# A change to a kernel

A Trainium2 kernel in raw Bass. Each change is traced through the code before it is run; then its result is given, and at the end why.

## The inputs

From the reference program:

~~~python
kernel_name = 'mk_gnn_ffn_d1_gnn_r32_29fac0'
~~~

The reference program's inputs, by name, type and shape:

~~~text
x: float32 [3125, 256]
src: int32 [50000]
dst: int32 [50000]
edge_weight: float32 [50000]
L0_gnn_W: float32 [256, 256]
L0_gnn_b: float32 [256]
L0_ffn_sW1: float32 [256, 256]
L0_ffn_sb1: float32 [256]
L0_ffn_sW2: float32 [256, 128]
L0_ffn_sb2: float32 [128]
L0_ffn_sW3: float32 [128, 256]
L0_ffn_sb3: float32 [256]
L0_ffn_eW1: float32 [4, 256, 128]
L0_ffn_eb1: float32 [4, 128]
L0_ffn_eW2: float32 [4, 128, 64]
L0_ffn_eb2: float32 [4, 64]
L0_ffn_eW3: float32 [4, 64, 256]
L0_ffn_eb3: float32 [4, 256]
L0_ffn_gW: float32 [256, 4]
L0_ffn_gb: float32 [4]
~~~

## The kernel

This version passes the check below. Parts that the changes do not touch are left out, as marked.

~~~python
from collections import namedtuple
from contextlib import ExitStack
import concourse.bass as bass
from concourse import mybir
P = 128
F32 = mybir.dt.float32
I32 = mybir.dt.int32
ALU = mybir.AluOpType
ACT = mybir.ActivationFunctionType
AX_X = mybir.AxisListType.X
LN_EPS = 1e-5
N_NODES, N_EDGES, D = 3125, 50000, 256
KD = D // P
N_TILES = -(-N_NODES // P)
TAIL = N_NODES - (N_TILES - 1) * P
PAIR = 2 * P
# ... lines 17 to 19 left out
COLS = 392
# ... lines 21 to 29 left out
BATCH = 12
QUADS = 3
N_BATCHES = -(-G_CHUNKS // BATCH)
BASES = 4 * N_BATCHES
BELOW = MARGIN
REACH = STEP * (BATCH - 1) + 2 * MARGIN + STEP
RAW_BATCHES = 2
RING = 3
KEEP = 6
ROW_SLOTS = RING * BATCH
WIN = 5
HI = N_TILES
GROUP = 4
BLOCK = 16
STEPS_A, STEPS_B, LOOK = 7, 8, 12
THRESH = STEPS_A * STEPS_B
# ... lines 46 to 52 stand in the diff
REC0 = [sum(LOADED[:v]) for v in range(len(DENSE))]
N_WINDOWS = sum(LOADED)
LAST_PAD = N_NODES - 1 + WIN
CHECK0 = G_NODES // STEP - 5
N_CHECK = N_CHUNKS - CHECK0
assert N_EDGES == N_NODES * P // STEP and max(WINDOWS) < THRESH
def chunk_at(b, pos):
    order = [TRIPLE * g + i for i in range(TRIPLE) for g in range(4)]
    order = [j for j in order if b * BATCH + j < G_CHUNKS]
    return order[pos]
def batch_size(b):
    return min(BATCH, G_CHUNKS - b * BATCH)
def quad(b, i):
    return [(pos, chunk_at(b, pos)) for pos in range(batch_size(b)) if chunk_at(b, pos) % TRIPLE == i]
def batches_of(u):
    lo, hi = u.tile * P, u.tile * P + u.tok
    step = STEP * BATCH
# ... lines 70 to 75 stand in the diff
def block_of(v, g):
    return [(w, t0 // BLOCK) for w, t0, _ in BLOCKS].index((v, g * GROUP // BLOCK))
# ... lines 78 to 88 stand in the diff
        pieces += [("mult", v, h) for h in range(HI)]
    names = ("lin", "turn", "l1a", "l1b", "l1c", "l2", "tgt", "spr", "l3")
    waiting = {"G": list(GATHERED), "D": list(DENSE)}
    open_units, merged = [], []
    def put(engine, at, *item):
        orders[engine].append((at, len(orders[engine]), item))
    def after(item, plus=0.0):
        return done[item] + plus if item in done else 1e9
    def batch_ready(b):
        t = gather[b]
        if b > 0:
            t = max(t, after(("batch", b - 1), 0.9))
# ... lines 101 to 103 left out
    def data_ready(u):
        if u.kind == "G":
            return after(("batch", batches_of(u)[-1]), 0.9)
# ... lines 107 to 110 left out
    def step_ready(name, u):
        q = units.index(u)
        before = units[q - 1] if q else None
        def free(step, plus):
            return after((step, before), plus) if before else 0.0
        return {"lin": lambda: max(after(("merge", u), 0.9) if u.kind == "G" else 0.0, free("lin", 0.8)),
                "turn": lambda: max(after(("lin", u), 3.6), free("tgt", 0.6)),
                "l1a": lambda: max(after(("turn", u), 0.8), free("l2", 1.3)),
                "l1b": lambda: 0.0,
                "l1c": lambda: after(("l1a", u), 1.0),
                "l2": lambda: after(("l1c", u), 1.0),
                "tgt": lambda: after(("l1a", u), 5.0),
                "spr": lambda: max(after(("tgt", u), 0.6), free("l3", 0.8)),
                "l3": lambda: max(after(("spr", u), 1.0), after(("l2", u), 1.9))}[name]()
    def piece_ready(item):
# ... lines 126 to 132 stand in the diff
        if h:
            return 0.0
        t = after(("build", max(k for k, (w, g) in enumerate(GROUPS) if w == v)), 1.0)
        return max(t, after(("lin", DENSE[v - 1]))) if v else t
    def cost(item):
        name = item[0]
        if name in ("batch", "build"):
            return 1.65 if name == "batch" else 1.13
        u = DENSE[item[1]] if name == "mult" else item[1]
        half = u.tok / PAIR
# ... lines 143 to 145 left out
    while batches or pieces or open_units or waiting["G"] or waiting["D"]:
        ready = []
        if batches:
            ready.append((batch_ready(*batches[0]), 0, ("batch",) + batches[0]))
        for rank, (u, left) in enumerate(open_units):
            ready.append((step_ready(left[0], u), 2 + rank, (left[0], u)))
        if len(open_units) < 2:
            for u in [waiting[kind][0] for kind in "DG" if waiting[kind]]:
                ready.append((start_ready(u), 1, ("merge" if u.kind == "G" else "lin", u)))
        if pieces:
            ready.append((piece_ready(pieces[0]), 9, pieces[0]))
        now = max(now, min(r[0] for r in ready))
        _, _, item = min((r for r in ready if r[0] <= now), key=lambda r: (r[1], r[0]))
        name, of = item[0], item[1]
        if name == "batch":
            batches.pop(0)
        elif name in ("build", "mult"):
            pieces.pop(0)
        elif of not in units:
            units.append(of)
            waiting[of.kind].pop(0)
            open_units.append((of, list(names if name == "merge" else names[1:])))
        else:
            left = next(l for u, l in open_units if u == of)
            left.pop(0)
            open_units = [(u, l) for u, l in open_units if l]
        begin, now = now, now + cost(item)
        done[item] = now
        put("pe", begin, *item)
        if name == "batch":
            b = of
            put("dve", max(after(("batch", b - RING), 0.05) if b >= RING else 0.0, begin - 6.0),
                "select", b)
            put("dve", max([begin - 5.0] + ([done[("merge", u)] + 0.05 for u in users_of(b - KEEP)]
                                            if b >= KEEP else [])), "place", b)
            put("act", now + 0.1, "windows", b)
        elif name == "build":
            v, g = GROUPS[of]
            if g * GROUP % BLOCK == 0:
                put("dve", max(0.0, begin - 5.5), "records", block_of(v, g))
# ... lines 186 to 191 stand in the diff
        elif name == "merge":
            put("act", now + 0.1, "sums", of)
        elif name == "lin":
            put("dve", begin - 2.0, "bias", of)
            put("dve", now + 0.1, "residual", of)
            put("act", now + 1.7, "std", of)
            put("dve", now + 2.2, "norm", of)
        elif name == "turn":
            put("act", now + 0.1, "xt", of)
        elif name == "l1a":
            put("dve", begin + 0.5, "route", of)
            put("act", begin + 1.2, "ex", of)
            put("dve", begin + 2.6, "rank", of)
            put("act", now + 0.1, "h1a", of)
            put("act", max(now + 0.2, begin + 3.6), "gex", of)
            put("dve", max(now + 0.3, begin + 4.6), "mix", of)
        elif name == "l1b":
            put("act", max(now + 0.1, done[("l1a", of)] + 0.9), "h1b", of)
        elif name == "l1c":
            put("act", max(now + 0.1, done[("l1a", of)] + 1.5), "h1", of)
        elif name == "l2":
            put("act", now + 0.1, "h2", of)
        elif name == "tgt":
            put("dve", now + 0.1, "turned", of)
        elif name == "spr":
            put("dve", max(now + 0.1, done[("l2", of)] + 1.0), "weigh", of)
        elif name == "l3":
# ... lines 219 to 224 stand in the diff
          ew1, b1, sw2, ew2, b2, sw3, ew3, b3, gate_w, gate_b, out, force_general=False):
    table = nc.dram_tensor("normalised_rows", [N_NODES, D], F32)
    assert len(UNITS) == len(GATHERED) + len(DENSE)
    assert any(unit.tok == PAIR for unit in UNITS[:UNITS.index(DENSE[-1])])
    with ExitStack() as ctx:
        def sb(name, shape, dt=F32):
            return ctx.enter_context(nc.sbuf_tensor(name, shape, dt))
        def bank(name):
# ... lines 233 to 235 left out
        x_sb = sb("x_sb", [P, N_TILES, D])
        xn_all = sb("xn_all", [P, N_TILES, D])
# ... lines 238 to 248 left out
        src_first = sb("src_first", [P, RAW_BATCHES * BATCH], I32)
        src_all = sb("src_all", [P, COLS], I32)
        dst_i = sb("dst_i", [P, COLS], I32)
# ... lines 252 to 254 left out
        w_all = sb("w_all", [P, COLS])
        starts = sb("starts", [P, COLS])
        rel = sb("rel", [P, BASES, TRIPLE])
        posn = sb("posn", [P, N_BATCHES])
        batch_at = sb("batch_at", [P, N_BATCHES])
        in_window = sb("in_window", [P, 1])
        slots = sb("slots", [P, SLOT])
        faults = sb("faults", [P, 8])
        fault = sb("fault", [P, 1])
        worst = sb("worst", [1, 1])
# ... lines 265 to 270 stand in the diff
        rows = sb("rows", [P, ROW_SLOTS, D])
        select = sb("select", [P, RING, BATCH, SLOT])
        windows = sb("windows", [P, KEEP, D])
        place = sb("place", [P, KEEP, REACH])
        records = sb("records", [P, N_WINDOWS + GROUP, 3], I32)
        hi_i = sb("hi_i", [P, N_WINDOWS], I32)
        lo_i = sb("lo_i", [P, N_WINDOWS], I32)
        hi_f = sb("hi_f", [P, N_WINDOWS])
        lo_f = sb("lo_f", [P, N_WINDOWS])
        wn_f = sb("wn_f", [P, N_WINDOWS])
        low_1h = sb("low_1h", [P, RING, GROUP, P])
        high_1h = sb("high_1h", [P, RING, GROUP, HI])
        node_1h = sb("node_1h", [P, RING, GROUP, WIN])
        high_node = sb("high_node", [P, RING, GROUP, HI, WIN])
        dense = sb("dense", [P, HI, max(WINDOWS) * WIN])
# ... lines 286 to 292 stand in the diff
        top_row = sb("top_row", [P, P])
        ones = sb("ones", [P, P])
        before = sb("before", [P, E, E])
        owner = sb("owner", [P, 2, P])
        gnn_wt_sb = sb("gnn_wt_sb", [P, KD, D])
        gnn_b_sb = sb("gnn_b_sb", [P, D])
        sw1_sb = sb("sw1_sb", [P, KD, D])
        ew1_sb = sb("ew1_sb", [P, KD, E, P])
# ... lines 301 to 304 left out
        sw3_sb = sb("sw3_sb", [P, D])
        ew3_sb = sb("ew3_sb", [P, 2, D])
        b3_sb = sb("b3_sb", [P, D])
        gate_w_sb = sb("gate_w_sb", [P, KD, E])
        gate_b_sb = sb("gate_b_sb", [P, E])
        sums = [sb(f"sums{k}", [P, KD, PAIR]) for k in range(2)]
        u = WorkingSet()
        u.x1 = [sb(f"x1_{k}", [P, 2, D]) for k in range(2)]
# ... lines 313 to 316 left out
        u.xn = sb("xn", [P, 2, D])
        u.xt = sb("xt", [P, KD, PAIR])
# ... lines 319 to 335 left out
        u.mix_t = sb("mix_t", [P, PAIR])
        u.h1 = sb("h1", [P, H1, PAIR])
        u.h2 = sb("h2", [P, 3, PAIR])
        u.y = sb("y", [P, 2, D])
# ... lines 340 to 345 left out
        window_ps = bank("window_ps")
# ... lines 347 to 351 left out
        u.hid_ps = [bank(f"hid{k}_ps") for k in range(2)]
# ... lines 353 to 356 left out
        groups = [(4 * g, 4) for g in range(6)] + [(N_TILES - 1, 1)]
        s_x = [sem(f"s_x{g}") for g in range(len(groups))]
# ... lines 359 to 376 left out
        s_normed_v = sem("s_normed_v")
# ... lines 378 to 383 left out
        s_row_normed_v = sem("s_row_normed_v")
# ... lines 385 to 391 left out
        s_smaller_n = sem("s_smaller_n")
        s_counted = sem("s_counted")
        s_begin = sem("s_begin")
# ... lines 395 to 400 left out
        s_table = sem("s_table")
# ... lines 402 to 406 left out
        s_windows = sem("s_windows")
        s_merged = sem("s_merged")
        s_records = [sem(f"s_records{i}") for i in range(len(BLOCKS))]
# ... lines 410 to 423 left out
            "ahead tied tied_before glow gex order rank kept ktotal kinv mix mix_turned mixt "
            "h1a h1b h1 l2 h2 spread mixed end y").split()
        s = {n: sem("ffn_" + n) for n in steps_of_unit}
        s_l1 = [sem(f"s_l1_{k}") for k in range(3)]
        s_held = {n: sem(f"s_held_{n}") for n in ("pool", "pe", "dve")}
        s_gen_rows = [sem(f"s_gen_rows{j}") for j in range(GEN)]
        s_gen_idx = sem("s_gen_idx")
        s_gen_rel = sem("s_gen_rel")
# ... lines 432 to 439 stand in the diff
            return [min(unit.tok - t * P, P) for t in range(unit.T)]
        def stores_of(unit):
            return 1 if unit.tok % P == 0 else 2
        def stores_before(n):
            return sum(stores_of(unit) for unit in UNITS[:n])
        def gathered_before(n):
            return sum(unit.kind == "G" for unit in UNITS[:n])
        def rows_wait(b, i):
            return 16 * sum(len(quad(c, i)) for c in range(b % RING, b + 1, RING))
        @block.sync
        def _(sp):
            sp.dma_start(src_first[:, :], src[:, 0:RAW_BATCHES * BATCH]).then_inc(s_first_src, 16)
            sp.dma_start(dst_i[:, CHECK0:N_CHUNKS - 1], dst[:, CHECK0:N_CHUNKS - 1]).then_inc(s_dense_edges, 16)
            for g, (t0, n) in enumerate(groups):
                if n == 4:
                    sp.dma_start(x_sb[:, t0:t0 + n, :],
                                 x[t0 * P:(t0 + n) * P, :].rearrange("(t p) d -> p t d", p=P)
                                 ).then_inc(s_x[g], 16)
                    if g == 3:
                        sp.dma_start(dst_i[:, 0:CHECK0], dst[:, 0:CHECK0]).then_inc(s_edges, 16)
                else:
                    sp.wait_ge(s_pad, 1)
                    sp.dma_start(x_sb[0:TAIL, t0, :], x[t0 * P:N_NODES, :]).then_inc(s_x[g], 16)
            sp.dma_start(nxt_i[:, 0:N_CHECK - 1], nxt[:, CHECK0:N_CHUNKS - 1]).then_inc(s_nxt, 16)
            sp.dma_start(src_all[:, 0:N_CHUNKS - 1], src).then_inc(s_src, 16)
            sp.dma_start(w_all[:, 0:N_CHUNKS - 1], wgt).then_inc(s_wgt, 16)
            def load(dst_ap, src_ap):
                sp.dma_start(dst_ap, src_ap).then_inc(s_w, 16)
            def load_records(i):
                v, t0, n = BLOCKS[i]
                if t0 == 0:
                    sp.wait_ge(s_begin_i, v + 1)
                with sp.Fori(0, n, GROUP) as t:
                    _, begins = nc.values_load_multi_w_load_instructions(
                        begin_i[0:1, v, bass.ds(t + t0, GROUP)], engines=[sp.engine], min_val=0,
                        max_val=N_EDGES - P, skip_runtime_bounds_check_because=
                        "VectorE takes the minimum with the last begin, and counts are not negative")
                    for k, at in enumerate(begins):
                        sp.dma_start(records[:, bass.ds(t + (REC0[v] + t0 + k), 1), :].rearrange(
                            "p t c -> p (t c)"), rec[bass.ds(at, P), :]).then_inc(s_records[i], 16)
            def load_weights():
                sp.wait_ge(s_pad, 2)
                load(gnn_b_sb[:, :], gnn_b.to_broadcast([P, D]))
# ... lines 483 to 493 left out
                load(b3_sb[0:E + 1, :], b3)
            def store(n):
                unit = UNITS[n]
                sp.wait_ge(s["y"], n + 1)
                whole, at = unit.tok // P, unit.tile * P
                sp.dma_start(out[at:at + whole * P, :].rearrange("(t p) d -> p t d", p=P),
                             u.y[:, 0:whole, :]).then_inc(s_out, 16)
                if whole < unit.T:
# ... lines 502 to 510 stand in the diff
                    stored += 1
            for n in range(stored, len(UNITS)):
                store(n)
            sp.wait_ge(s_out, 16 * stores_before(len(UNITS)))
            for i in range(len(BLOCKS)):
                sp.wait_ge(s_records[i], 16 * BLOCKS[i][2])
        @block.gpsimd
        def _(pool):
            pool.iota(starts[:, :], pattern=[[STEP, COLS]], base=-MARGIN, channel_multiplier=0,
# ... lines 520 to 538 left out
            for b in range(RAW_BATCHES):
                for i in range(QUADS):
                    for pos, j in quad(b, i):
                        c = b * BATCH + j
                        pool.indirect_dma_start(
                            rows[:, b * BATCH + pos, :], None, x[:, :],
# ... lines 545 to 547 left out
            pool.wait_ge(s_table, 16 * len(groups))
            pool.wait_ge(s_flag, 1)
            with pool.If(pool.value_load(flag[0:1, 0:1], min_val=0, max_val=1)):
                for b in range(RAW_BATCHES, N_BATCHES):
                    for i in range(QUADS):
                        slot = b % RING * QUADS + i
                        if b >= RING:
                            pool.wait_ge(s_used[slot], b // RING)
                        for pos, j in quad(b, i):
                            c = b * BATCH + j
                            pool.indirect_dma_start(
                                rows[:, b % RING * BATCH + pos, :], None, table[:, :],
                                bass.IndirectOffsetOnAxis(ap=src_all[:, c:c + 1], axis=0)
# ... lines 561 to 567 stand in the diff
                    for j in range(GEN):
                        pool.indirect_dma_start(
                            rows[:, j, :], None, table[:, :],
                            bass.IndirectOffsetOnAxis(ap=src_now[:, j:j + 1], axis=0)
                        ).then_inc(s_gen_rows[j], 16)
        @block.scalar
        def _(act):
            last_chunk = slice(N_CHUNKS - 1, N_CHUNKS)
            act.wait_ge(s_pad, 1)
            act.dma_start(dst_i[0:TAIL_EDGES, last_chunk], dst_tail).then_inc(s_dense_edges, 16)
            act.dma_start(nxt_i[0:TAIL_EDGES, N_CHECK - 1:N_CHECK], nxt_tail).then_inc(s_nxt, 16)
            act.dma_start(w_all[0:TAIL_EDGES, last_chunk], wgt_tail).then_inc(s_wgt, 16)
            act.dma_start(src_all[0:TAIL_EDGES, last_chunk], src_tail).then_inc(s_src, 16)
# ... lines 581 to 587 stand in the diff
                else:
                    act.dma_start(table[t0 * P:N_NODES, :], xn_all[0:TAIL, t0, :]).then_inc(s_table, 16)
            def normalise_rows(b):
                c = slice(b * BATCH, (b + 1) * BATCH)
                act.wait_ge(s_row_var, b + 1)
# ... lines 593 to 599 stand in the diff
            for g, (t0, n) in enumerate(groups):
                r = P if n == 4 else TAIL
                act.wait_ge(s_var0, g + 1)
                act.activation(std0[0:r, t0:t0 + n], mv0[0:r, t0:t0 + n, 1], ACT.Sqrt,
                               bias=eps[0:r, :]).then_inc(s_std0, 1)
                if g:
                    store_table(g - 1)
                act.wait_ge(s_shift0, g + 1)
                for t in range(t0, t0 + ACT_TILES[g]):
# ... lines 609 to 611 left out
            store_table(len(groups) - 1)
            for b in range(RAW_BATCHES):
                normalise_rows(b)
            def copy_windows(b):
                full = P if batch_size(b) == BATCH else SLOT * len(quad(b, 0))
# ... lines 617 to 619 left out
                act.activation(windows[0:full, b % KEEP, :], window_ps[0:full, 0:D],
                               ACT.Copy).then_inc(s_windows, 1)
# ... lines 622 to 632 left out
            def copy_sums(n):
                unit = UNITS[n]
                if unit.kind == "G":
# ... lines 636 to 664 left out
            def relu1(q, k):
# ... lines 666 to 669 left out
                for m in (2 * k, 2 * k + 1):
                    last = act.activation(u.h1[:, m, 0:tok],
                                          by_half(u.hid_ps[k % 2])[:, m % 2, 0:tok],
                                          ACT.Relu, bias=b1_sb[:, m:m + 1])
                last.then_inc(s[("h1a", "h1b", "h1")[k]], 1)
            def relu2(q):
# ... lines 676 to 679 left out
                act.activation(u.h2[:, 0, 0:tok], u.hid_ps[1][:, 0:tok], ACT.Relu,
                               bias=b2_sb[:, 0:1])
                for k in range(2):
                    last = act.activation(u.h2[:, 1 + k, 0:tok],
                                          by_half(u.hid_ps[0])[:, k, 0:tok],
# ... lines 685 to 687 left out
            with act.If(act.value_load(flag[0:1, 0:1], min_val=0, max_val=1)):
                for name, what in ORDER["act"]:
                    q = UNITS.index(what) if what in UNITS else what
# ... lines 691 to 706 left out
                    else:
                        relu1(q, ("h1a", "h1b", "h1").index(name))
# ... lines 709 to 711 left out
                    copy_turned(q)
                    gates_exp(q)
                    relu1(q, 0)
                    weights_exp(q)
                    relu1(q, 1)
                    relu1(q, 2)
                    relu2(q)
        @block.tensor
# ... lines 720 to 726 stand in the diff
            pe.wait_ge(s_edge, 1)
            pe.matmul(u.tok_ps[:, 0:BASES], top_row[:, :],
                      dst_f[:, 0:BASES * TRIPLE:TRIPLE], start=True, stop=True)
            for g in range(4):
                last = pe.matmul(u.mid_ps[SLOT * g:SLOT * (g + 1), 0:N_BATCHES], top_row[:, 0:SLOT],
                                 dst_f[:, TRIPLE * g:BASES * TRIPLE:BATCH], start=True, stop=True)
            last.then_inc(s_base, 1)
# ... lines 734 to 749 stand in the diff
                    for pos, j in quad(b, i):
                        g = j // TRIPLE
                        final = b * BATCH + j + 1 == G_CHUNKS or i == TRIPLE - 1
                        last = pe.matmul(window_ps[SLOT * g:SLOT * (g + 1), 0:D],
                                         select[:, b % RING, j, :],
                                         rows[:, b % RING * BATCH + pos, :], start=(i == 0), stop=final)
                    last.then_inc(s_used[b % RING * QUADS + i], 1)
            def merge(n):
                unit = UNITS[n]
                mine = batches_of(unit)
                pe.wait_ge(s_windows, mine[-1] + 1)
# ... lines 761 to 764 left out
                for b in mine:
                    full = P if batch_size(b) == BATCH else SLOT * len(quad(b, 0))
                    at = STEP * BATCH * b - BELOW
                    lo, hi = max(lo_node, at), min(lo_node + unit.tok, at + REACH)
                    for k in range(KD):
                        last = pe.matmul(
                            gathered_ps[:, k * PAIR + lo - lo_node:k * PAIR + hi - lo_node],
# ... lines 772 to 787 left out
            def multiply(v, h):
                if h == 0:
                    pe.wait_ge(s_build_copied, sum(w <= v for w, _ in GROUPS))
                    if v:
                        pe.wait_ge(s_copied["D"], v)
                tok = DENSE[v].tok
                for k in range(KD):
                    last = pe.matmul(dense_ps[:, k * PAIR:k * PAIR + tok],
# ... lines 796 to 800 left out
            def linear(q, ready, count):
# ... lines 802 to 804 left out
                pe.wait_ge(ready, count)
                if q:
                    pe.wait_ge(s["x1"], q)
                for t, r in enumerate(rows_of(unit)):
                    for k in range(KD):
                        last = pe.matmul(gathered_ps[0:r, t * D:(t + 1) * D],
# ... lines 811 to 813 left out
            def turn(q):
# ... lines 815 to 817 left out
                for t in range(UNITS[q].T):
                    for k in range(KD):
                        last = pe.transpose(u.mid_ps[:, k * PAIR + t * P:k * PAIR + (t + 1) * P],
# ... lines 821 to 830 left out
            def layer1(q, b):
# ... lines 832 to 836 left out
                for m in (2 * b, 2 * b + 1):
                    for k in range(KD):
                        w = sw1_sb[:, k, m * P:(m + 1) * P] if m < 2 else ew1_sb[:, k, m - 2, :]
                        last = pe.matmul(by_half(u.hid_ps[b % 2])[:, m % 2, 0:tok],
# ... lines 841 to 843 left out
            def layer2(q):
                tok = UNITS[q].tok
                pe.wait_ge(s["h1"], q + 1)
                for k in range(KD):
                    pe.matmul(u.hid_ps[1][:, 0:tok], sw2_sb[:, k, :], u.h1[:, k, 0:tok],
                              start=(k == 0), stop=(k == KD - 1))
                for e in range(E):
                    low = 64 * (e % 2)
                    last = pe.matmul(by_half(u.hid_ps[0])[low:low + 64, e // 2, 0:tok],
# ... lines 853 to 869 left out
            def layer3(q):
                pe.wait_ge(s["mixed"], q + 1)
                for t, r in enumerate(rows_of(UNITS[q])):
                    o = u.tok_ps[0:r, t * D:(t + 1) * D]
                    c = slice(t * P, t * P + r)
                    pe.matmul(o, u.h2[:, 0, c], sw3_sb[:, :], start=True, stop=False)
                    for k in range(2):
                        pe.matmul(o, u.h2[:, 1 + k, c], ew3_sb[:, k, :], start=False, stop=False)
                    last = pe.matmul(o, u.mix_t[:, c], b3_sb[:, :], start=False, stop=True)
                last.then_inc(s["end"], 1)
            with pe.If(pe.value_load(flag[0:1, 0:1], min_val=0, max_val=1)):
                for name, what, *more in ORDER["pe"]:
# ... lines 882 to 887 stand in the diff
                        build_group(q)
                    elif name == "mult":
                        multiply(q, more[0])
                    elif name == "lin":
                        linear(q, s_copied[what.kind], what.i + 1)
                    elif name == "turn":
                        turn(q)
                    elif name == "l1a":
# ... lines 896 to 899 left out
                    elif name == "l1c":
                        layer1(q, 2)
                    elif name == "l2":
                        layer2(q)
                    elif name == "tgt":
                        turn_gates(q)
                    elif name == "spr":
                        spread(q)
# ... lines 908 to 913 stand in the diff
                    pe.sem_inc(s_held["pe"], 1)
                    with pe.Fori(0, N_TILES) as t:
                        step = g * N_TILES + t + 1
                        pe.wait_ge(s_gen_sel, step)
                        for k in range(KD):
                            for j in range(GEN):
                                last = pe.matmul(agg_ps[:, k, 0:P],
                                                 rows[:, j, k * P:(k + 1) * P],
# ... lines 922 to 936 left out
        def _(dve):
# ... lines 938 to 942 left out
            dve.memset(dst_i[:, N_CHUNKS - 1:COLS], LAST_PAD)
            dve.memset(nxt_i[:, N_CHECK - 1:N_CHECK], LAST_PAD)
            dve.memset(src_all[:, N_CHUNKS - 1:COLS], N_NODES - 1)
            dve.memset(w_all[:, N_CHUNKS - 1:COLS], 0.0)
# ... lines 947 to 951 left out
            dve.memset(ones[:, :], 1.0)
# ... lines 953 to 958 left out
            def statistics(g):
                t0, n = groups[g]
# ... lines 961 to 969 left out
            def reciprocals(g):
                t0, n = groups[g]
# ... lines 972 to 978 left out
                for t in range(t0 + ACT_TILES[g], t0 + n):
                    last = dve.tensor_scalar(xn_all[:, t, :], x_sb[:, t, :], mv0[:, t, 0:1],
                                             rstd0[:, t:t + 1], ALU.subtract, ALU.mult)
                if n > ACT_TILES[g]:
                    last.then_inc(s_normed_v, 1)
            def rulers():
                dve.wait_ge(s_const, 3)
                dve.tensor_scalar(steps5[:, :], iota[:, 0:THRESH], float(WIN), None,
                                  ALU.mult).then_inc(s_steps5, 1)
                dve.tensor_scalar(batch_at[:, :], iota[:, 0:N_BATCHES], float(STEP * BATCH), None,
# ... lines 989 to 1002 left out
            def count_smaller(v):
                first = DENSE[v].tile * P
                if v:
                    dve.wait_ge(s_smaller_n, v)
                else:
                    dve.wait_ge(s_dense_edge, 1)
                    dve.wait_ge(s_steps5, 1)
                dve.tensor_scalar(thresholds[:, :], steps5[:, :], float(first), None,
                                  ALU.add).then_inc(s_smaller, 1)
                dve.wait_ge(s_smaller, 2 * v + 1)
                cols = dst_f[:, first // STEP - 4:PADDED]
                banded = bass.AP(cols.tensor, cols.offset,
                                 [list(cols.ap[0]), [STEPS_A * 0 + 5, STEPS_A], [0, STEPS_B], [1, LOOK]])
                limits = thresholds[:, :].rearrange("p (a b) -> p a b", a=STEPS_A).unsqueeze(3)
                dve.tensor_tensor(smaller[:, :, :].rearrange("p (a b) i -> p a b i", a=STEPS_A), banded,
                                  limits.to_broadcast([P, STEPS_A, STEPS_B, LOOK]),
                                  ALU.is_lt).then_inc(s_smaller, 1)
                dve.wait_ge(s_smaller, 2 * v + 2)
                dve.tensor_reduce(smaller_n[:, v, :], smaller[:, :, :], AX_X,
                                  ALU.add).then_inc(s_smaller_n, 1)
# ... lines 1023 to 1034 stand in the diff
                dve.tensor_scalar(begin_i[:, v, :], begin_f[:, v, :], skipped, float(N_EDGES - P),
                                  ALU.add, ALU.min).then_inc(s_begin_i, 1)
            def edge_places():
                dve.wait_ge(s_edge, 1)
                dve.wait_ge(s_base, 1)
                dve.scalar_tensor_tensor(
                    out=rel[:, :, :], in0=dst_f[:, 0:BASES * TRIPLE].rearrange("p (w t) -> p w t", t=TRIPLE),
                    scalar=(SLOT - 1) / 2,
                    in1=u.tok_ps[:, 0:BASES].unsqueeze(2).to_broadcast([P, BASES, TRIPLE]),
# ... lines 1044 to 1073 left out
            def choose_path():
                dve.wait_ge(s_fault_t, 1)
                dve.tensor_reduce(worst[:, :], u.mid_ps[0:1, 0:P], AX_X, ALU.max).then_inc(s_worst, 1)
                dve.wait_ge(s_worst, 1)
                dve.tensor_scalar(flag[:, :], worst[:, :], -1.0e9 if force_general else 0.25, None,
                                  ALU.is_lt).then_inc(s_flag, 1)
            def row_statistics(b):
                c = slice(b * BATCH, (b + 1) * BATCH)
                for i in range(QUADS):
                    dve.wait_ge(s_rows[b * QUADS + i], rows_wait(b, i))
# ... lines 1084 to 1089 stand in the diff
                    last = dve.bn_aggr(row_mv[:, j, :], row_stats[:, j, :])
                last.then_inc(s_row_var, 1)
            def row_shifts(b):
                c = slice(b * BATCH, (b + 1) * BATCH)
                dve.wait_ge(s_row_std, b + 1)
                dve.reciprocal(row_rstd[:, c], row_std[:, c]).then_inc(s_row_rstd, 1)
                dve.wait_ge(s_row_rstd, b + 1)
# ... lines 1097 to 1106 stand in the diff
            count_smaller(0)
            statistics(1)
            reciprocals(0)
            begin_windows(0)
            for g in range(2, len(groups)):
                statistics(g)
                reciprocals(g - 1)
# ... lines 1114 to 1129 stand in the diff
                        dve.wait_ge(s_used[b % RING * QUADS + i], b // RING)
                n = batch_size(b)
                if b == 0:
                    dve.wait_ge(s_wgt, 16 * 2)
                c = slice(b * BATCH, b * BATCH + n)
                chosen = select[:, b % RING, 0:n, :]
                shape = [P, n, SLOT]
                dve.tensor_tensor(chosen, slots[:, :].unsqueeze(1).to_broadcast(shape),
                                  rel[:, :, :].rearrange("p w t -> p (w t)")[:, c].unsqueeze(
# ... lines 1139 to 1149 left out
            def split_records(i):
                v, t0, n = BLOCKS[i]
                c = slice(REC0[v] + t0, REC0[v] + t0 + n)
# ... lines 1153 to 1163 left out
                dve.scalar_tensor_tensor(out=wn_f[:, c], in0=wn_f[:, c], scalar=float(DENSE[v].tile * P),
                                         in1=steps5[:, t0:t0 + n], op0=ALU.subtract,
                                         op1=ALU.subtract).then_inc(s_parts, 1)
            def onehots(k):
                v, g = GROUPS[k]
                n = min(GROUP, WINDOWS[v] - g * GROUP)
                c = slice(REC0[v] + g * GROUP, REC0[v] + g * GROUP + n)
# ... lines 1171 to 1190 left out
            def add_bias(q):
                unit = UNITS[q]
                if q == 0:
                    dve.wait_ge(s_w, 16 * N_LOADS)
                    dve.wait_ge(s_normed, len(groups))
                xq = x_sb[:, unit.tile:unit.tile + unit.T, :]
                dve.tensor_tensor(xq, xq, gnn_b_sb[:, :].unsqueeze(1).to_broadcast([P, unit.T, D]),
# ... lines 1198 to 1307 left out
                unit = UNITS[q]
                if q >= 2:
                    dve.wait_ge(s["lin"], q - 1)
                at = unit.tile * P
                dve.tensor_copy(sums[q % 2][:, :, 0:unit.tok],
                                agg_all[:, :, at:at + unit.tok]).then_inc(s_combined, 1)
            with dve.If(dve.value_load(flag[0:1, 0:1], min_val=0, max_val=1)):
                for name, what in ORDER["dve"]:
# ... lines 1316 to 1321 stand in the diff
                        split_records(q)
                    elif name == "onehot":
                        onehots(q)
                    elif name == "bias":
                        add_bias(q)
                    elif name == "residual":
                        residual(q)
                    elif name == "norm":
# ... lines 1330 to 1332 left out
                    elif name == "rank":
                        rank(q)
                    elif name == "mix":
                        mix(q)
                    elif name == "turned":
                        keep_turned(q)
                    elif name == "weigh":
                        weigh(q)
# ... lines 1341 to 1346 stand in the diff
                dve.memset(agg_all[:, :, :], 0.0).then_inc(s_gen_add, 1)
                with dve.Fori(0, COLS // GEN) as g:
                    dve.wait_ge(s_gen_add, g * N_TILES + 1)
                    c = bass.ds(g * GEN, GEN)
                    dve.tensor_copy(w_now[:, :], w_all[:, c])
                    dve.tensor_copy(rel_now[:, :], dst_f[:, c]).then_inc(s_gen_rel, 1)
                    dve.tensor_copy(src_now[:, :], src_all[:, c]).then_inc(s_gen_idx, 1)
                    with dve.Fori(0, N_TILES) as t:
# ... lines 1355 to 1369 left out
                dve.wait_ge(s_gen_add, (COLS // GEN) * N_TILES + 1)
# ... lines 1371 to 1381 left out
def kernel(x, src, dst, edge_weight, L0_gnn_W, L0_gnn_b, L0_ffn_sW1, L0_ffn_sb1, L0_ffn_sW2,
# ... lines 1383 to 1398 left out
    ew3 = np.asarray(L0_ffn_eW3).reshape(2, P, D).transpose(1, 0, 2)
# ... lines 1400 to 1416 left out
    out = nc.dram_tensor("out", (N_NODES, D), F32, kind="ExternalOutput").ap()
    build(nc, *args, out)
    return run_bass_kernel_spmd(nc, [arrays], core_ids=[0]).results[0]["out"]
~~~

## The check

Each version is built for the chip and then run in the instruction-level simulator with its race detector on. The run must end, and the outputs must be finite and agree with the reference within bounds. A version can fail by a data race, a semaphore race, a deadlock, NaN or inf, wrong values, a read of memory that it has not written, or a refusal by the build. The simulator fills memory that was never written with NaN and refuses most reads of bytes that still belong to an earlier tile.

## Change 1, to the kernel above

~~~diff
--- before.py
+++ after.py
@@ -46,7 +46,8 @@
 PADDED = 408
 FAR = 1.0e6
 Unit = namedtuple("Unit", "kind i tile T tok")
-GATHERED = [Unit("G", 0, 0, 1, P)] + [Unit("G", i, 2 * i - 1, 2, PAIR) for i in range(1, 10)]
+GATHERED = [Unit("G", 0, 0, 1, P)] + [Unit("G", i, 2 * i - 1, 2, PAIR) for i in range(1, 9)]
+GATHERED += [Unit("G", 9, 17, 1, P), Unit("G", 10, 18, 1, P)]
 DENSE = [Unit("D", 0, 19, 2, PAIR), Unit("D", 1, 21, 2, PAIR), Unit("D", 2, 23, 2, P + TAIL)]
 WINDOWS = [-(-u.tok // WIN) for u in DENSE]
 LOADED = [-(-n // GROUP) * GROUP for n in WINDOWS]
@@ -70,6 +71,7 @@
     return [b for b in range(N_BATCHES) if step * b - BELOW < hi and step * b - BELOW + REACH > lo]
 def users_of(b):
     return [u for u in GATHERED if b in batches_of(u)]
+COUNT_AT = 5
 GROUPS = [(v, g) for v in range(len(DENSE)) for g in range(-(-WINDOWS[v] // GROUP))]
 BLOCKS = [(v, t0, min(BLOCK, LOADED[v] - t0)) for v in range(len(DENSE))
           for t0 in range(0, LOADED[v], BLOCK)]
@@ -78,11 +80,12 @@
 def schedule():
     orders = {n: [] for n in ("pe", "act", "dve")}
     done, units = {}, []
-    now, clock, gather = 34.0, 3.4, {}
+    now, clock, gather = 40.0, 37.0, {}
     batches = [(b,) for b in range(N_BATCHES)]
     for b, i in [(b, i) for b in range(N_BATCHES) for i in range(QUADS)]:
-        clock += 1.25 * len(quad(b, i))
-        gather[b] = clock + 3.0 if b >= RAW_BATCHES else 37.0 + 5.0 * b
+        if b >= RAW_BATCHES:
+            clock += 1.3 * len(quad(b, i))
+        gather[b] = clock + 2.8 if b >= RAW_BATCHES else 44.0 + 3.0 * b
     pieces = []
     for v in range(len(DENSE)):
         pieces += [("build", k) for k, (w, g) in enumerate(GROUPS) if w == v]
@@ -126,7 +129,7 @@
         if item[0] == "build":
             k = item[1]
             v, g = GROUPS[k]
-            t = 24.0 + 0.75 * (REC0[v] + g // 4 * BLOCK + BLOCK)
+            t = 32.0 + 0.75 * (REC0[v] + g // 4 * BLOCK + BLOCK)
             t = max(t, after(("build", k - 1), 1.6)) if k else t
             return max(t, after(("mult", v - 1, HI - 1))) if v and g == 0 else t
         _, v, h = item
@@ -186,6 +189,11 @@
             put("dve", max(after(("build", of - RING), 0.05) if of >= RING else 0.0, begin - 4.0),
                 "onehot", of)
             put("act", now + 0.1, "built", of)
+            if of == COUNT_AT:
+                for w in range(1, len(DENSE)):
+                    put("dve", begin - 3.9, "count", w)
+                    put("pe", now, "counted", w)
+                    put("dve", now + 0.1, "begin", w)
         elif name == "mult":
             if item[2] == HI - 1:
                 put("act", now + 0.1, "sums", DENSE[of])
@@ -219,6 +227,8 @@
             put("dve", now + 0.1, "finish", of)
     return {e: [item for _, _, item in sorted(o, key=lambda r: r[:2])] for e, o in orders.items()}, units
 ORDER, UNITS = schedule()
+STAGES = [item[0] for item in ORDER["pe"]]
+COUNTED_BEHIND = STAGES[:STAGES.index("counted")].count("batch")
 class WorkingSet:
     pass
 def build(nc, x, src, src_tail, dst, dst_tail, nxt, nxt_tail, wgt, wgt_tail, rec, gnn_wt, gnn_b, sw1,
@@ -265,6 +275,7 @@
         flag = sb("flag", [1, 1], I32)
         steps5 = sb("steps5", [P, THRESH])
         thresholds = sb("thresholds", [P, THRESH])
+        smaller = sb("smaller", [P, THRESH, LOOK])
         smaller_n = sb("smaller_n", [P, len(DENSE), THRESH])
         begin_f = sb("begin_f", [P, len(DENSE), THRESH])
         begin_i = sb("begin_i", [P, len(DENSE), THRESH], I32)
@@ -286,7 +297,6 @@
         dense_flat = dense[:, :, :].rearrange("p h n -> p (h n)")
         away, crowded = dense_flat[:, 0:COLS], dense_flat[:, COLS:COLS + N_CHECK]
         falling = dense_flat[:, COLS + N_CHECK:COLS + 2 * N_CHECK]
-        smaller = dense_flat[:, 2 * COLS:2 * COLS + THRESH * LOOK].rearrange("p (n i) -> p n i", i=LOOK)
         ident = sb("ident", [P, P])
         iota = sb("iota", [P, REACH])
         part = sb("part", [P, 1])
@@ -432,8 +442,8 @@
         s_gen_sel = sem("s_gen_sel")
         s_gen_sum = sem("s_gen_sum")
         s_gen_add = sem("s_gen_add")
-        ACT_TILES = (3, 3, 3, 3, 3, 3, 1)
-        ACT_ROWS = 8
+        ACT_TILES = (3, 3, 4, 4, 4, 4, 1)
+        ACT_ROWS = (12, 8)
         N_LOADS = 13
         block = ctx.enter_context(nc.Block())
         def rows_of(unit):
@@ -502,9 +512,11 @@
                     sp.dma_start(out[N_NODES - TAIL:N_NODES, :],
                                  u.y[0:TAIL, whole, :]).then_inc(s_out, 16)
             load_records(0)
+            load_records(1)
+            sp.wait_ge(s_table, 16 * len(groups))
             load_weights()
             stored = 0
-            for i in range(1, len(BLOCKS)):
+            for i in range(2, len(BLOCKS)):
                 load_records(i)
                 if i in (4, 7, 8, 9):
                     store(stored)
@@ -561,7 +573,7 @@
                             ).then_inc(s_rows[slot], 16)
             with pool.Else():
                 pool.wait_ge(s_row_normed, RAW_BATCHES)
-                pool.wait_ge(s_row_normed_v, RAW_BATCHES)
+                pool.wait_ge(s_row_normed_v, 1)
                 with pool.Fori(0, COLS // GEN) as g:
                     pool.wait_ge(s_gen_idx, g + 1)
                     pool.sem_inc(s_held["pool"], 1)
@@ -581,7 +593,7 @@
             def store_table(g):
                 t0, n = groups[g]
                 act.wait_ge(s_normed, g + 1)
-                act.wait_ge(s_normed_v, min(g + 1, 6))
+                act.wait_ge(s_normed_v, min(g + 1, 2))
                 if n == 4:
                     act.dma_start(table[t0 * P:(t0 + n) * P, :].rearrange("(t p) d -> p t d", p=P),
                                   xn_all[:, t0:t0 + n, :]).then_inc(s_table, 16)
@@ -593,7 +605,7 @@
                 act.activation(row_std[:, c], row_mv[:, c, 1], ACT.Sqrt,
                                bias=eps[:, :]).then_inc(s_row_std, 1)
                 act.wait_ge(s_row_shift, b + 1)
-                for j in range(b * BATCH, b * BATCH + ACT_ROWS):
+                for j in range(b * BATCH, b * BATCH + ACT_ROWS[b]):
                     last = act.activation(rows[:, j, :], rows[:, j, :], ACT.Identity,
                                           bias=row_shift[:, j:j + 1], scale=row_rstd[:, j:j + 1])
                 last.then_inc(s_row_normed, 1)
@@ -720,7 +732,7 @@
         def _(pe):
             def count(v):
                 pe.wait_ge(s_smaller_n, v + 1)
-                pe.matmul(u.hid_ps[v % 2][:, v * THRESH:(v + 1) * THRESH], ones[:, :],
+                pe.matmul(window_ps[:, D + v * THRESH:D + (v + 1) * THRESH], ones[:, :],
                           smaller_n[:, v, :], start=True, stop=True).then_inc(s_counted, 1)
             pe.wait_ge(s_pad, 2)
             count(0)
@@ -734,16 +746,19 @@
             pe.wait_ge(s_const, 7)
             pe.wait_ge(s_fault, 1)
             pe.transpose(u.mid_ps[0:1, 0:P], fault[:, :], ident[:, :]).then_inc(s_fault_t, 1)
-            for v in range(1, len(DENSE)):
-                count(v)
             pe.wait_ge(s_flag, 1)
             def select_batch(b):
                 pe.wait_ge(s_select, b + 1)
                 if b:
                     pe.wait_ge(s_windows, b)
+                if b == 0:
+                    pe.wait_ge(s_begin, 1)
+                if b == COUNTED_BEHIND:
+                    pe.wait_ge(s_begin, len(DENSE))
                 if b < RAW_BATCHES:
                     pe.wait_ge(s_row_normed, b + 1)
-                    pe.wait_ge(s_row_normed_v, b + 1)
+                    if ACT_ROWS[b] < BATCH:
+                        pe.wait_ge(s_row_normed_v, 1)
                 for i in range(QUADS):
                     pe.wait_ge(s_rows[b % RING * QUADS + i], rows_wait(b, i))
                 for i in range(QUADS):
@@ -882,6 +897,9 @@
                     q = UNITS.index(what) if what in UNITS else what
                     if name == "batch":
                         select_batch(q)
+                    elif name == "counted":
+                        pe.wait_ge(s_windows, COUNTED_BEHIND)
+                        count(q)
                     elif name == "merge":
                         merge(q)
                     elif name == "build":
@@ -908,6 +926,8 @@
                     else:
                         layer3(q)
             with pe.Else():
+                for v in range(1, len(DENSE)):
+                    count(v)
                 with pe.Fori(0, COLS // GEN) as g:
                     for j in range(GEN):
                         pe.wait_ge(s_gen_rows[j], 16 * (g + 1))
@@ -1023,12 +1043,12 @@
             def begin_windows(v):
                 first = DENSE[v].tile * P
                 skipped = float(P * (first // STEP - 4))
-                dve.wait_ge(s_counted, v + 1)
+                dve.wait_ge(s_counted, len(DENSE) if v else 1)
                 dve.scalar_tensor_tensor(
                     out=begin_f[:, v, :].rearrange("p (a b) -> p a b", a=STEPS_A),
                     in0=iota[:, 0:STEPS_A].unsqueeze(2).to_broadcast([P, STEPS_A, STEPS_B]),
                     scalar=float(P * 5),
-                    in1=u.hid_ps[v % 2][:, v * THRESH:(v + 1) * THRESH].rearrange(
+                    in1=window_ps[:, D + v * THRESH:D + (v + 1) * THRESH].rearrange(
                         "p (a b) -> p a b", a=STEPS_A),
                     op0=ALU.mult, op1=ALU.add).then_inc(s_begin, 1)
                 dve.wait_ge(s_begin, v + 1)
@@ -1084,6 +1104,8 @@
                     for pos, _ in quad(b, i):
                         j = b * BATCH + pos
                         last = dve.bn_stats(row_stats[:, j, :], rows[:, j, :])
+                    if b == 0 and i == 0:
+                        choose_path()
                 last.then_inc(s_row_stats, 1)
                 dve.wait_ge(s_row_stats, b + 1)
                 for j in range(b * BATCH, (b + 1) * BATCH):
@@ -1097,10 +1119,11 @@
                 dve.scalar_tensor_tensor(out=row_shift[:, c], in0=row_mv[:, c, 0], scalar=-1.0,
                                          in1=row_rstd[:, c], op0=ALU.mult,
                                          op1=ALU.mult).then_inc(s_row_shift, 1)
-                for j in range(b * BATCH + ACT_ROWS, (b + 1) * BATCH):
+                for j in range(b * BATCH + ACT_ROWS[b], (b + 1) * BATCH):
                     last = dve.tensor_scalar(rows[:, j, :], rows[:, j, :], row_mv[:, j, 0:1],
                                              row_rstd[:, j:j + 1], ALU.subtract, ALU.mult)
-                last.then_inc(s_row_normed_v, 1)
+                if ACT_ROWS[b] < BATCH:
+                    last.then_inc(s_row_normed_v, 1)
             rulers()
             dense_edge_floats()
             statistics(0)
@@ -1114,16 +1137,9 @@
             edge_floats()
             reciprocals(len(groups) - 1)
             edge_places()
-            row_statistics(0)
-            choose_path()
-            row_shifts(0)
-            for b in range(1, RAW_BATCHES):
+            for b in range(RAW_BATCHES):
                 row_statistics(b)
                 row_shifts(b)
-            for v in range(1, len(DENSE)):
-                count_smaller(v)
-            for v in range(1, len(DENSE)):
-                begin_windows(v)
             def selectors(b):
                 if b >= RING:
                     for i in range(QUADS):
@@ -1316,6 +1332,10 @@
                     q = UNITS.index(what) if what in UNITS else what
                     if name == "select":
                         selectors(q)
+                    elif name == "count":
+                        count_smaller(q)
+                    elif name == "begin":
+                        begin_windows(q)
                     elif name == "place":
                         placement(q)
                     elif name == "records":
@@ -1341,6 +1361,10 @@
                     else:
                         finish(q)
             with dve.Else():
+                for v in range(1, len(DENSE)):
+                    count_smaller(v)
+                for v in range(1, len(DENSE)):
+                    begin_windows(v)
                 dve.wait_ge(s_src, 16 * 2)
                 dve.wait_ge(s_wgt, 16 * 2)
                 dve.wait_ge(s_table, 16 * len(groups))
~~~

### Trace

1. Hunks in order.
 - `GATHERED`: old unit 9 (tiles 17 and 18) becomes units 9 and 10, one tile each.
 - `COUNT_AT = 5`, and the schedule's clocks: they order the three compute queues and the units.
 - New items: `count` and `begin` on dve, `counted` on pe; `COUNTED_BEHIND`.
 - `smaller` leaves `dense_flat` for its own [P, 56, 12] tensor.
 - `ACT_TILES` (s_normed_v total 6 to 2); `ACT_ROWS` per batch (s_row_normed_v total 2 to 1).
 - SP: two record blocks, then a wait on s_table, then the weights.
 - Counts move from hid_ps to window_ps columns D + 56v; select_batch gains s_begin waits.
 - `choose_path` moves inside row_statistics(0); counts and begins for v = 1, 2 move into both branches.

2. Tiles. Unit 8 has tile 15 and covers 15, 16; unit 9 covers 17; unit 10 covers 18; dense starts at 19. No tile is lost or doubled. Indices stay 0..10, so `linear(q, s_copied[what.kind], what.i + 1)` counts properly. For tok = 128, `stores_of` gives 1, `whole` is 1, and `store` moves y[:, 0:1, :] into 128 rows. `stores_before` follows UNITS. `rows_of` gives [128]. Tile 17 spans nodes 2176 to 2304; `batches_of` selects every overlapping batch, and merge clips each to `lo_node + unit.tok`. The start flags are in lines left out; unit 0 already uses the one-tile shape. Does the short tail unit read unwritten second-tile bytes? The assertion requires an earlier PAIR unit, and the split removes only one of the nine gathered ones.

3. Normalisation counts. Groups 0 and 1 have n = 4 and ACT_TILES 3, so DVE increments s_normed_v at g = 0 and 1. For g = 2..5 the DVE range is `t0+4..t0+4`, and the increment is guarded by `n > ACT_TILES[g]`. Group 6 has n = 1. `min(g + 1, 2)` asks 1, 2, 2, and so on: reachable and sufficient. ScalarE takes the four tiles behind s_shift0. Whether an unprinted line waits on s_normed_v for more cannot be settled.

4. Raw rows. b = 0: ScalarE covers 0..11, the DVE range is empty, and the guard prevents use of an unset `last`. b = 1: ScalarE covers 12..19, DVE covers 20..23 and raises s_row_normed_v to 1. PE batch 0 waits only s_row_normed 1; batch 1 waits s_row_normed 2 and s_row_normed_v 1. Pool's Else waits 2 and 1. Every row has a writer and a wait.

5. Does the early flag release a writer too soon? `choose_path` waits s_fault_t, produced by PE after s_fault, both independent of row statistics. After it, quads 1 and 2 still assign `last`, so s_row_stats is attached to a bn_stats. Pool entering If writes batch 2 in slots 24..35, untouched by raw batches; batch 3 reuses slot 0 only after s_used. PE batches 0 and 1 still wait for normalised rows. DVE's PSUM read of mid_ps ends before s_worst, hence before s_flag. Closed.

6. Count geometry. THRESH = 56: v = 0 is columns 256..311, v = 1 is 312..367, v = 2 is 368..423, all within 512 and disjoint from 0..255. The Trainium skill's PSUM page says a first matmul clears accumulation bits over the bank in its quadrants, not data. Could `count(1)` break a window sum? It is its own PE item, outside select_batch, so each window sum is finished. count(2) clears count(1)'s bits but leaves its values, and nothing accumulates there.

7. Bank collision, since same bank and quadrant conflicts even at disjoint columns. count(0): the DVE read ends at s_begin 1, and batch 0 waits for that. Before counts 1 and 2, PE waits `s_windows, COUNTED_BEHIND`; batches 0..COUNTED_BEHIND-1 have all been copied by ScalarE. Would DVE read count 1 while PE writes count 2? begin_windows(1) waits s_counted 3, both done. Then batch COUNTED_BEHIND waits s_begin 3, after both DVE reads. Should COUNTED_BEHIND be 0, both tests apply to batch 0 and remain reachable. count(1) against begin 0's read: DVE waits s_begin 1 before the conversion and only later produces s_smaller_n 2. Closed.

8. Order of the new items. The two `counted` share one time and adjoin by insertion index; a batch starting at exactly `now` is inserted later, so it follows them. On dve both counts precede begins by time. begin(1) waits for PE to pass build 5; its onehot is at begin-4.0, before it on dve. Earlier dve items depend on PE items with earlier times. PE's next batch needs s_begin 3 from begins at now+0.1, whose dependencies are already issued. ScalarE's windows items have times at batch end + 0.1 and do not need the begins. No cycle appears. Integers are not in UNITS, so `q` is 1 or 2.

9. Semaphore arithmetic: s_smaller reaches 2, 4, 6; s_smaller_n 1, 2, 3; s_counted 1, then 3; s_begin 1, 2, 3, all by one engine each. thresholds and `smaller` are rewritten only after s_smaller_n v, whose reduce has completed. `smaller` is fully written before that reduce and no longer shares bytes with dense, which ScalarE may now be filling.

10. SP. WINDOWS are 52, 52, 37; LOADED 52, 52, 40; blocks 0..3, 4..7, 8..10. Block 4 waits s_begin_i 2, from begin(1) near build 5, while v = 1 builds begin at 13 after mult 0. The s_table wait needs ScalarE's seven stores, which depend on x loads issued earlier by SP, not on weights. Can stores block records? Block 10 follows store(3): builds at 146 or later, the fourth unit starts near 135. Records moved 8 later and gathers less, so the margin grows. Exact unit costs are left out.

11. Else branch. PE runs count(1), count(2); DVE runs both counts, then both begins waiting s_counted 3. No window copies occur there, and later PE work waits s_gen_sel from DVE after the begins.

12. Space grows by 56·12·4 = 2688 bytes per partition; the total cannot be formed from the printed lines.

13. The riskiest access is counts sharing window_ps with window sums; `pe.wait_ge(s_windows, COUNTED_BEHIND)` and `pe.wait_ge(s_begin, len(DENSE))` close both sides. Remaining doubt is in unprinted space and in the reordered schedule. The forecast is that the check is met.

Verdict before the run: it passes the check (chance of passing: 84 in 100).

### Result

The version passed the check. It also gave the right result on a Trainium2 chip.

## Why change 1 passed

A near version failed with a data race:

~~~text
PsumBankConflict: PSUM bank conflict (core 0): DVE READ(window_ps) and the earlier PE WRITE(window_ps) both use PSUM bank 0, partitions 0-31, and nothing orders them: the earlier instruction is PE instruction #87 and engine DVE is only synchronized with PE instructions through #86.
Prior Instruction I-3085 :  PE Matmult wait:S[s_smaller_n]>=3 out=[dt.float32@window_ps_set+368:[[512, 128], [1, 56]]] in=[dt.float32@smaller_n_set+112:[[168, 128], [1, 56]], dt.float32@ones_set:[[128, 128], [1, 128]]] start_tensor_calc=True stop_tensor_calc=True tile_size=(128, 128) tile_position=(0, 0)  update:S[s_counted]++1
[cut]
~~~

From that version to this one:

~~~diff
--- before.py
+++ after.py
@@ -1044,5 +1044,5 @@
                 first = DENSE[v].tile * P
                 skipped = float(P * (first // STEP - 4))
-                dve.wait_ge(s_counted, v + 1)
+                dve.wait_ge(s_counted, len(DENSE) if v else 1)
                 dve.scalar_tensor_tensor(
                     out=begin_f[:, v, :].rearrange("p (a b) -> p a b", a=STEPS_A),
@@ -1364,4 +1364,5 @@
                 for v in range(1, len(DENSE)):
                     count_smaller(v)
+                for v in range(1, len(DENSE)):
                     begin_windows(v)
                 dve.wait_ge(s_src, 16 * 2)
~~~

The most fragile place is bank 0 of `window_ps`, which now holds both window sums and all three counts. Disjoint columns do not help: the Trainium skill's PSUM page says that two engines on one bank and quadrant at once collide.

`pe.wait_ge(s_windows, COUNTED_BEHIND)` keeps the late counts behind ScalarE's copies. `pe.wait_ge(s_begin, len(DENSE))` holds the next batch until DVE has read them. Between the counts, `dve.wait_ge(s_counted, len(DENSE) if v else 1)` makes DVE's first late read wait for both matmuls.

The near version waited for `v + 1`, so `begin_windows(1)` needed only 2. The message shows PE #87 waiting `s_smaller_n` >= 3 and writing at +368 = 256 + 2·56, which is `count(2)`. DVE was synchronized only through #86, likely `count(1)`. The read is therefore likely that of `begin_windows(1)`, in the scheduled branch, where both counts precede both begins.

The second hunk is needed with the first. In the old Else loop, `begin_windows(1)` would wait for `s_counted` 3 before `count_smaller(2)` had run, while PE's `count(2)` waits for `s_smaller_n` 3. That deadlock was not run.

The trace in hindsight. Step 7 decided it: it asks whether DVE reads count 1 while PE writes count 2 and closes it with `s_counted` 3.

Step 2 is false in "Indices stay 0..10": the gathered indices ran 0..9 before the change and run 0..10 after it. They stay consecutive, so its conclusion holds.

Step 10 is false in "gathers less" as a general claim: the modelled shift for gathered batches is 2.8 + 0.6b, so 8.2 at b = 9, against 8 for records. At b = 6 it is 6.4.

Step 10's "unit 0 starts near 57" is false: with the left-out lines the model starts it near 50; step 9's "ScalarE may now be filling" rests on left-out lines. Step 13 names two waits and omits the `s_counted` wait that stops the near version's conflict. The pass settles the doubts about space, the left-out waits on `s_normed_v` and the scheduled order for the path run; it does not show that the other branch was run.

To carry over. When several small matmul results move into one shared PSUM bank, check each reader against the next matmul into that bank as well as its own producer. If its wait is raised to cover them all, check in every branch that the engine issues all their inputs before it waits.
